# A change to a kernel

A Trainium2 kernel in Tile. Each change is traced through the code before it is run; then its result is given, and at the end why.

## The inputs

The reference program's inputs, by name, type and shape:

~~~text
x: float32 [8, 256, 56, 56]
L0_conv_w_reduce: float32 [64, 256]
L0_conv_b_reduce: float32 [64]
L0_conv_w_span: float32 [784, 64]
L0_conv_b_span: float32 [784]
L1_conv_w1: float32 [256, 256, 3, 3]
L1_conv_w2: float32 [256, 256, 3, 3]
L1_conv_g1: float32 [256]
L1_conv_b1: float32 [256]
L1_conv_g2: float32 [256]
L1_conv_b2: float32 [256]
~~~

## The kernel

This version passes the check below. Parts that the changes do not touch are left out, as marked.

~~~python
from contextlib import ExitStack
from itertools import chain
import concourse.bass as bass
import concourse.tile as tile
from concourse import mybir, bass_isa
from concourse._compat import with_exitstack
F32 = mybir.dt.float32
F32R = mybir.dt.float32r
AF = mybir.ActivationFunctionType
ALU = mybir.AluOpType
AX = mybir.AxisListType
PSUM = bass.MemoryType.PSUM
DRAM = bass.MemoryType.DRAM
SBUF = bass.MemoryType.SB
P = 128
B, C, H, W = 8, 256, 56, 56
HW = H * W
CT = C // P
K, PAD, G = 7, 3, 16
KK = K * K
CR = C // 4
GN_EPS = 1e-5
BN_EPS = 1e-5
CH = P // 2
NCQ = C // CH
GQ = G // NCQ
GP = GQ // 2
HH = H // 2
NHW = HH * W
PY, PX = 3, 8
TY, TX = 10, W // PX
NP = PY * PX
NT = 2 * (TY - 1) * TX
NE = 2 * TX
QY, QX = PY + K - 1, PX + K - 1
NQ = QY * QX
LEAD = (PY - 1) * QX + PX - 1
WL = LEAD + NQ
HQ = TY * PY + K - 1
UNITS = ((0, 3, 0), (3, 3, 0), (6, 2, 0), (8, 4, 3), (12, 4, 2), (16, 4, 3), (20, 4, 2))
NU = GP * len(UNITS)
A_COLS = (NT * NP + NE * PX) * GQ
PER_ROW = (2, 2, 2, 1, 2, 2, 1, 2, 2, 0)
NQB = 5
PLEAD = 2
ENDS = (0, TY - 2, TY - 1)
RIM_AT = 1
NCB = 4
NC = NHW // NCB
WT = 6
HT = H // 4 // 2
HR = 4 * HT
NH = HR * W
NM = HT * W
RAW = HR + 1
WP = W + 2
SCALE = 6.0
ORDER = (1, 2, 3, 4, 0, 5)
QN, QJ = 48, 3 * C // 48
QS = WT
SLOT = (0, 2, 3, 4, 5, 1)
QM, QM2 = 6, 12
@with_exitstack
def involution_tri_block_kernel(
    ctx: ExitStack, tc: tile.TileContext,
    x, x_nb, w_red, b_red, w_line, b_tile, w_all, b_all, w1, w2, g1, b1, g2, b2, grp, ident, half, rims, out,
):
    nc = tc.nc
    out = out.rearrange("b c h w -> b c (h w)")
    const = ctx.enter_context(tc.tile_pool(name="const", bufs=1))
    small = ctx.enter_context(tc.tile_pool(name="small", bufs=2))
    dram = ctx.enter_context(tc.tile_pool(name="dram", bufs=1, space=DRAM))
    def scratch(name):
        return [[dram.tile([P, HW], F32, tag=f"{name}_{b}_{t}", name=f"{name}_{b}_{t}")
                 for t in range(CT)] for b in range(B)]
    x1_d, y1_d, y2_d = scratch("x1d"), scratch("y1d"), scratch("y2d")
    wq_d = [dram.tile([P, QS * CT * 3 * C], F32, tag=f"wqd{i}", name=f"wqd{i}") for i in range(2)]
    def const_tile(shape, name):
        return const.tile(shape, F32, tag=name, name=name)
    def loaded(shape, name, src):
        t_ = const_tile(shape, name)
        nc.scalar.dma_start(t_, src)
        return t_
    grp_sb = loaded([P, P], "grp_sb", grp)
    g1_sb, b1_sb, g2_sb, b2_sb = (
        loaded([P, CT], name + "_sb", src)
        for name, src in (("g1", g1), ("b1", b1), ("g2", g2), ("b2", b2)))
    st1, st2 = (const_tile([P, CT, 2, 2 * B + 1], name) for name in ("st1", "st2"))
    nc1, nc2 = (const_tile([P, CT], name) for name in ("nc1", "nc2"))
# ... lines 90 to 92 left out
    def rstd_of(var, eps, name):
        n = var.shape[1]
        ve = small.tile([P, n], F32, tag=f"rs_ve{n}", name=f"ve_{name}")
        nc.vector.tensor_scalar(ve, var, eps, None, ALU.add)
        sq = small.tile([P, n], F32, tag=f"rs_sq{n}", name=f"sq_{name}")
        nc.scalar.activation(sq, ve, AF.Sqrt)
        r0 = small.tile([P, n], F32, tag=f"rs_r0{n}", name=f"r0_{name}")
        nc.vector.reciprocal(r0, sq)
        e = small.tile([P, n], F32, tag=f"rs_e{n}", name=f"e_{name}")
# ... lines 102 to 104 left out
        r = small.tile([P, n], F32, tag=f"rs_r{n}", name=f"r_{name}")
        nc.vector.tensor_tensor(r, r0, e, ALU.mult)
        return r
    def image_stats(st, xt, j):
        nc.vector.bn_stats(st[:, j, :], xt[:, j * NC:(j + 1) * NC])
    def group_norm_params(mv, dst, psum_tile, name, means=None):
        n = mv.shape[1]
        ps = psum_tile(f"gnp_{name}")
# ... lines 113 to 115 left out
        gm = small.tile([P, n, 2], F32, tag=f"gn_gm{n}", name=f"gm_{name}")
# ... lines 117 to 119 left out
        d = small.tile([P, n], F32, tag=f"gn_d{n}", name=f"d_{name}")
# ... lines 121 to 126 left out
        var = small.tile([P, n], F32, tag=f"gn_var{n}", name=f"var_{name}")
# ... lines 128 to 131 left out
    def batch_norm_params(stats, shift, gamma, beta, name):
        mv = small.tile([P, CT, 2], F32, tag="bn_mv", name=f"bmv_{name}")
        nc.vector.tensor_reduce(mv, stats, AX.X, ALU.add)
        nc.vector.tensor_scalar(mv, mv, 1.0 / (B * HW), None, ALU.mult)
        d = small.tile([P, CT], F32, tag="bn_d", name=f"bd_{name}")
# ... lines 137 to 146 left out
    def piece_of(pool, name):
        return pool.tile([P, (4 + QS) * QN], F32, tag="piece", bufs=2, name=f"piece_{name}")
    def paced(events):
        for r in range(max(events) + 1):
            for f in events.get(r, ()):
                f()
            yield
# ... lines 154 to 156 left out
        def col(n=1):
            n_cols[0] += n
            return cols[:, n_cols[0] - n:n_cols[0]]
# ... lines 160 to 162 left out
        held = {}
        def fetch(j):
            held[j] = piece_of(pool, name)[:, :f]
            nc.sync.dma_start(held[j], w_dram[:, j * f:(j + 1) * f])
        def seek(j):
            v = w[:, j * f:(j + 1) * f] if w is not None else held[j]
            nc.vector.tensor_reduce(mx[:, j:j + 1], v, AX.X, ALU.max)
            nc.vector.tensor_reduce(mn[:, j:j + 1], v, AX.X, ALU.min)
            if w is not None:
                nc.scalar.activation(v, v, AF.Identity, accum_out=s[:, j:j + 1])
        def add(j):
            nc.vector.tensor_reduce(s[:, j:j + 1], held.pop(j), AX.X, ALU.add)
# ... lines 175 to 184 left out
        sums, ends = col(), col(2)
# ... lines 186 to 194 left out
        ps = psum_tile(f"ends_{name}")
        nc.tensor.matmul(ps[:, P:P + 1], v[:, :P], sums, start=True, stop=True)
        nc.tensor.transpose(ps[:2, :P], ends, transposer)
        mean, top = cols[:, 0:1], mx[:, 0:1]
# ... lines 199 to 204 left out
        ps = psum_tile(f"all_{name}")
# ... lines 206 to 222 left out
        held = {}
        def part(x, k):
            return x[:, k * QN:(k + 1) * QN]
        def fetch(k):
            v = held[k] = piece_of(pool, name)
            nc.sync.dma_start(v[:, :3 * QN], w_dram[:, k * 3 * QN:(k + 1) * 3 * QN])
        def ternary(k):
            w, u = held[k][:, :3 * QN], held[k][:, 3 * QN:]
            g = u[:, :3 * QN]
            nc.vector.tensor_scalar(g, w, mean, hi, ALU.subtract, ALU.is_gt)
            nc.vector.tensor_scalar(w, w, mean, lo, ALU.subtract, ALU.is_lt)
            nc.vector.tensor_tensor(g, g, w, ALU.subtract)
            j = k % QJ
            c0, c1 = max(C, j * QN) - j * QN, min(2 * C, (j + 1) * QN) - j * QN
            if c0 < c1:
                g1 = part(u, 0)[:, c0:c1]
                nc.vector.tensor_scalar(g1, g1, 2.0, None, ALU.mult)
            nc.vector.tensor_tensor(part(w, 0), part(u, 1), part(u, 2), ALU.add)
        def planes_of(k):
            w, u = held[k][:, :3 * QN], held[k][:, 3 * QN:]
            e, f = part(w, 0), part(w, 1)
            g1, g0, g2 = (part(u, k) for k in range(3))
            nc.vector.scalar_tensor_tensor(f, g2, 4.0, g0, ALU.mult, ALU.add)
            nc.vector.tensor_tensor(part(u, 3), e, g1, ALU.add)
            nc.vector.tensor_tensor(part(u, 4), e, g1, ALU.subtract)
            nc.vector.scalar_tensor_tensor(part(u, 5), g1, 2.0, f, ALU.mult, ALU.add)
            nc.vector.scalar_tensor_tensor(part(u, 6), g1, -2.0, f, ALU.mult, ALU.add)
        def store(k):
            o = k // QJ * 3 * C + k % QJ * QN
            nc.sync.dma_start(
                bass.AP(dst[:].tensor, dst[:].offset + o,
                        [[QS * CT * 3 * C, P], [CT * 3 * C, QS], [1, QN]]),
                held.pop(k)[:, 4 * QN:])
# ... lines 256 to 261 left out
    def weights(i, k):
        w = (wqb if k in ORDER[4:] else wqa).tile([P, CT, 3, C], F32R, tag=f"wq{k}",
                                                  name=f"wq{i}_{k}")
        n = CT * 3 * C
        nc.sync.dma_start(w.rearrange("p t k o -> p (t k o)").bitcast(F32),
                          wq_d[i - 1][:, SLOT[k] * n:(SLOT[k] + 1) * n])
        return w
    def load(i, n, src_d):
        b, h = n // 2, n % 2
        raws = []
        for t in range(CT):
            raw = rawp.tile([P, RAW * W], F32, tag=f"raw{t}", name=f"raw{i}_{n}_{t}")
            r0 = h * (H - RAW)
            nc.sync.dma_start(raw, src_d[b][t][:, r0 * W:(r0 + RAW) * W])
            raws.append(raw)
        return raws
    def conv_phase(i, begun, src_d, norm, stats, shift, dst_d, follow):
        wq, raws = begun
        def temp(name, tag, bufs):
            return tmpp.tile([P, CT, HT * WP], F32, tag=tag, bufs=bufs, name=name)
        def transform(n, raws, out):
# ... lines 283 to 293 left out
            def d(k):
                return xp[:, k % 4, :, k // 4:k // 4 + HT, :].rearrange("p t r w -> p t (r w)")
            def lin(dst, x, c, y):
                nc.vector.scalar_tensor_tensor(dst, x, c, y, ALU.mult, ALU.add)
            def keep(k, r):
                hi, lo = (planes.tile([P, CT, HT * WP], F32R, tag=f"pl{j}",
                                      name=f"pl{i}_{n}_{k}_{j}") for j in range(2))
                nc.scalar.copy(hi, r)
                nc.vector.tensor_tensor(lo, r, hi.bitcast(F32), ALU.subtract)
                out[k] = [v.rearrange("p t (r w) -> p t r w", w=WP) for v in (hi, lo)]
            def tmp(name):
                return temp(f"{name}{i}_{n}", "ta", 4)
            def res(k):
                return temp(f"r{k}{i}_{n}", "tr", 4)
# ... lines 308 to 341 left out
        def statistics(n, y):
            if n == 0:
                mv = small.tile([P, CT, 2], F32, tag="sh_mv", name=f"sh_mv{i}")
                for to in range(CT):
                    st = small.tile([P, 6], F32, tag=f"sh_st{to}", name=f"sh_st{i}_{to}")
                    nc.vector.bn_stats(st, y[:, to, :NM])
                    nc.vector.bn_aggr(mv[:, to, :], st)
                nc.vector.tensor_scalar(shift, mv[:, :, 0], -1.0, None, ALU.mult)
            yield from sums(n, [y[:, to] for to in range(CT)])
        def sums(n, ys):
            for to, v in enumerate(ys):
                for j, f in enumerate((AF.Identity, AF.Square)):
                    dummy = wk.tile([P, NH], F32, tag="dummy", name=f"dummy{i}_{n}_{to}_{j}")
                    if len(v.shape) > 2:
                        dst = dummy[:, :v.shape[1] * v.shape[2]].rearrange(
                            "p (r w) -> p r w", w=v.shape[2])
                    else:
                        dst = dummy
                    nc.scalar.activation(dst, v, f, bias=shift[:, to:to + 1],
                                         accum_out=stats[:, to, j, n:n + 1])
                    yield
        def last_rows(n, y, k0, m):
            for _ in sums(n, [y[:, to].rearrange("p (r k) -> p r k", k=4 * W)
                              [:, :, k0 * W:(k0 + m) * W] for to in range(CT)]):
                pass
        def row_stats(st, y, k, j):
            for to in range(CT):
                v = y[:, to].rearrange("p (r k) -> p r k", k=4 * W)[:, :, k * W:(k + 1) * W]
                nc.vector.bn_stats(st[:, to, j], v)
        def row_sums(n, st):
            mv = st[:, :, 2, :2]
            for to in range(CT):
                nc.vector.bn_aggr(mv[:, to, :], st[:, to, :2].rearrange("p n s -> p (n s)"))
            sq = st[:, :, 2, 2]
            nc.vector.tensor_tensor(mv[:, :, 0], mv[:, :, 0], shift, ALU.add)
            nc.vector.tensor_tensor(sq, mv[:, :, 0], mv[:, :, 0], ALU.mult)
            nc.vector.tensor_tensor(mv[:, :, 1], mv[:, :, 1], sq, ALU.add)
            nc.vector.tensor_scalar(stats[:, :, :, n], mv, 2.0 * HT * W, None, ALU.mult)
        done = iter(())
        nxt, begun = {}, ({}, None)
        for _ in transform(0, raws, nxt):
# ... lines 383 to 387 left out
        for n in range(2 * B):
# ... lines 389 to 398 left out
            y = wk.tile([P, CT, NH], F32, tag="y", bufs=2, name=f"y{i}_{n}")
            yr = [y.rearrange("p o (r k w) -> p o k r w", k=4, w=W)[:, :, k] for k in range(4)]
            def row_of(k, x, c, z, op):
                for to in range(CT):
                    nc.vector.scalar_tensor_tensor(yr[k][:, to], x[:, to], c, z[:, to],
                                                   ALU.mult, op)
            def half(name):
                return wk.tile([P, CT, HT, W], F32, tag=name, name=f"{name}{i}_{n}")
            m = {}
            for k in ORDER:
                ps = ps_c.tile([P, CT, 512], F32, tag="conv", name=f"c{i}_{n}_{k}")
                for to in range(CT):
                    c, last = 0, CT * 3 * 2 - 1
                    for part in cur[k]:
                        for t in range(CT):
                            for dx in range(3):
# ... lines 415 to 417 left out
                                c += 1
                if final and follow:
                    begun[0][k] = weights(i + 1, k)
                m[k] = ps[:, :, :NM].rearrange("p o (r w) -> p o r w", w=W)
                next(done, None)
                if k in (2, 4):
                    e = half("e")
                    nc.scalar.copy(e, m[k])
                if k == 2:
                    s, d = half("s"), half("d")
# ... lines 428 to 455 left out
            for to in range(CT):
                (nc.scalar if final else nc.sync).dma_start(
                    dst_d[b][to][:, h * NH:(h + 1) * NH], y[:, to])
            done = statistics(n, y)
        return begun
    with ExitStack() as ph1:
        ps_p = ph1.enter_context(tc.tile_pool(name="ps_p", bufs=3, space=PSUM))
        ps_a = ph1.enter_context(tc.tile_pool(name="ps_a", bufs=2, space=PSUM))
        def ps_tile(name):
            return ps_p.tile([P, 2, 512], F32, tag="ps", name=name)
        def ps_one(name):
            return ps_a.tile([P, 512], F32, tag="pa", name=name)
        def ps_flat(name):
            return ps_tile(name).rearrange("p a f -> p (a f)")
        apool = ph1.enter_context(tc.tile_pool(name="apool", bufs=1))
        early = ph1.enter_context(tc.tile_pool(name="early", bufs=1))
        fix = ph1.enter_context(tc.tile_pool(name="fix", bufs=1))
        xpool = ph1.enter_context(tc.tile_pool(name="xpool", bufs=2 * NCQ - 1, side="right"))
        work = ph1.enter_context(tc.tile_pool(name="work", bufs=2))
        apool1 = ph1.enter_context(tc.tile_pool(name="apool1", bufs=1))
        def load_x(b, c, j):
            if j == 0:
                xs[b, c] = xpool.tile([P, NHW], F32, tag="x", name=f"x_{b}_{c}")
            part = slice(j * NHW // 2, (j + 1) * NHW // 2)
            nc.sync.dma_start(xs[b, c][:, part], x[b, c, :, part])
        def gn1_stats(b, c, j):
            if j == 0:
                gst1[c] = small.tile([P, NCB, 6], F32, tag="gn_st", name=f"st_{b}_{c}")
                if c == 0:
                    mvs[b] = small.tile([P, NCQ, 2], F32, tag="gn_mv", name=f"mv_{b}")
            image_stats(gst1[c], xs[b, c], j)
            if j == NCB - 1:
                nc.vector.bn_aggr(mvs[b][:, c, :], gst1[c].rearrange("p n s -> p (n s)"))
        def params(b):
            dst = small.tile([P, NCQ, 2], F32, tag="gn1", name=f"gn1_{b}")
            means = []
            yield from group_norm_params(mvs.pop(b), dst, ps_one, f"a{b}", means)
            for c in range(NCQ):
                nc.vector.tensor_scalar(
                    wrn[:, c, :].rearrange("p (i r) -> p i r", i=2),
                    wr[:, c, :].unsqueeze(1).to_broadcast([P, 2, CR]),
                    dst[:, c, 0:1], None, ALU.mult)
            scale2 = small.tile([P, NCQ, 2], F32, tag="gn1s", name=f"gn1s_{b}")
            for j in range(2):
                nc.vector.tensor_scalar(scale2[:, :, j], dst[:, :, 0], half_sb[:, j:j + 1], None,
                                        ALU.mult)
            shift = small.tile([P, NCQ], F32, tag="gn1b", name=f"gn1b_{b}")
            nc.vector.tensor_tensor(shift, dst[:, :, 1], bsum, ALU.mult)
            dg = work.tile([P, 2 * PX * (TY - 1) * TX], F32, tag="add", bufs=1,
                           name=f"dg_{b}")[:, :NCQ * P].rearrange("p (c f) -> p c f", c=NCQ)
            for c in range(NCQ):
                nc.gpsimd.tensor_scalar(dg[:, c], ident_sb, means[0][:, c, 0:1], None, ALU.mult)
            yield
            yield
            ps = ps_one(f"br_{b}")
            for c in range(NCQ):
                for i in range(2):
                    nc.tensor.matmul(ps[i * CR:(i + 1) * CR, :1], wr[:CH, c, :], dst[:CH, c, 1:2],
                                     start=(c == 0), stop=(c == NCQ - 1))
            yield
            nc.vector.tensor_tensor(brn, br, ps[:, :1], ALU.add)
            ps = ps_one(f"rim_{b}")
            nc.tensor.matmul(ps[:NQ, :NCQ * P], ones[:, :NQ], dg.rearrange("p c f -> p (c f)"),
                             start=True, stop=True)
            rim = small.tile([P, NCQ, P], F32, tag="rim", bufs=1, name=f"rim_{b}")
            nc.scalar.copy(rim[:NQ].rearrange("p c f -> p (c f)"), ps[:NQ, :NCQ * P])
            prm[b] = dst, scale2, shift, rim
        def gn2_params(b0, b1):
            yield from group_norm_params(
                mv2[:, b0:b1].rearrange("p b t s -> p (b t) s"),
                gn2h[:, b0:b1].rearrange("p b t s -> p (b t) s"), ps_one, f"gn2_{b0}")
            for h in range(2):
                rows = slice(h * CH, (h + 1) * CH)
                nc.vector.tensor_copy(gn2[rows, b0:b1], gn2h[rows, b0:b1, h::2, :])
        gst1, mvs = {}, {}
        prm, xs = {}, {}
        for c in range(NCQ):
            for j in range(2):
                load_x(0, c, j)
        def fixed(shape, name, src=None, pool=fix):
            t_ = pool.tile(shape, F32, tag=name, name=name)
            if src is not None:
                nc.scalar.dma_start(t_, src)
            return t_
        kr = [fixed([P, PX, NT + (NE if py == 0 else 0)], f"kr{py}", pool=early)
              for py in range(PY)]
        wl = fixed([P, NCQ, GP, WL], "wl", pool=early)
        bt = fixed([NQ, NCQ, GQ, NP], "bt", pool=early)
        wsum, wsx = fixed([P, G], "wsum"), fixed([P, NCQ, CH], "wsx")
        rims_sb = fixed([P, 11], "rims_sb", rims)
        bsum, ones = fixed([P, NCQ], "bsum"), fixed([P, P], "ones")
        wr, wrn = fixed([P, NCQ, CR], "wr"), fixed([P, NCQ, 2 * CR], "wrn")
        ident_sb = fixed([P, P], "ident_sb", ident)
        half_sb = fixed([P, 2], "half_sb", half)
        br, brn = fixed([P, 1], "br"), fixed([P, 1], "brn")
        for j in range(2):
            nc.scalar.dma_start(br[j * CR:(j + 1) * CR, :], b_red)
            nc.scalar.dma_start(wr[j * CH:(j + 1) * CH], w_red.rearrange("(t p) o -> p t o", p=CH))
        nc.scalar.dma_start(wl, w_line)
        nc.scalar.dma_start(bt, b_tile)
        nc.gpsimd.memset(ones, 1.0)
        nf = CT * 9 * C
        wf = apool1.tile([P, A_COLS], F32, tag="a1", name="wf")
        for j in range(2):
            o = j * nf // 2
            nc.sync.dma_start(wf[:, o:o + nf // 2], w1[:, o:o + nf // 2])
        def reduce(b, py):
            n = len(range(py, HH, PY))
            for i0 in range(0, n, TY // 2):
                m = min(TY // 2, n - i0)
                ps = ps_tile(f"pk_{b}_{py}_{i0}")
                r0 = i0 * PY + py
                for c in range(NCQ):
                    for h in range(2):
                        rows = slice(h * CH, (h + 1) * CH)
                        src = xs[b, c].rearrange("p (r w) -> p r w", w=W)
                        nc.tensor.matmul(ps[:, h, :m * W], wrn[rows, c, :],
                                         src[rows, r0:r0 + (m - 1) * PY + 1:PY, :],
                                         start=(c == 0), stop=(c == NCQ - 1))
                src = ps[:, :, :m * W].rearrange("p h (k x) -> p h x k", x=PX)
                whole = min(m, TY - 1 - i0)
                nc.scalar.activation(
                    kr[py][:, :, :NT].rearrange("p x (h k) -> p h x k", h=2)
                    [:, :, :, i0 * TX:(i0 + whole) * TX],
                    src[:, :, :, :whole * TX], AF.Identity, bias=brn)
                if whole < m:
                    nc.scalar.activation(
                        kr[py][:, :, NT:].rearrange("p x (h k) -> p h x k", h=2),
                        src[:, :, :, whole * TX:], AF.Identity, bias=brn)
        def load_q(b, c, ty):
            q = qpool.tile([P, TX, P], F32, tag="q", name=f"q_{b}_{c}_{ty}")
            nc.sync.dma_start(q[:NQ].rearrange("p k c -> p (k c)"),
                              x_nb[b, c, PY * ty * QX:PY * ty * QX + NQ, :])
            return q
        def rim_of(b, c):
            sides = work.tile([P, 2, P], F32, tag="sides", name=f"sides_{b}_{c}")
            ends = work.tile([P, 9, CH], F32, tag="ends", name=f"ends_{b}_{c}")
            rim = prm[b][3][:, c]
            for dst, k0, k1, f0, f1 in ((sides, 0, 2, 0, P), (ends[:, :3], 2, 5, 0, CH),
                                        (ends[:, 3:], 5, 11, CH, P)):
                shape = [NQ, k1 - k0, f1 - f0]
                nc.gpsimd.tensor_tensor(dst[:NQ], rims_sb[:NQ, k0:k1].unsqueeze(2).to_broadcast(shape),
                                        rim[:NQ, f0:f1].unsqueeze(1).to_broadcast(shape), ALU.mult)
            around[b, c] = sides, ends
        def fill_rim(b, c, ty):
            v = loads[b, c, ty][:NQ, ::TX - 1]
            nc.gpsimd.tensor_tensor(v, v, around[b, c][0][:NQ], ALU.add)
        def views(a):
            n = NT * GQ * NP
            return (a[:NQ, :n].rearrange("q (t f) -> q t f", t=NT),
                    a[:NQ, n:].rearrange("q (t f) -> q t f", t=NE))
        def constant(b, c):
            n = (TY - 1) * TX
            xv = xs[b, c][:, :(TY - 1) * PY * W].rearrange("p (t y w) -> p y t w", y=PY, w=W)
            scale, bias = prm[b][0][:, c, 1:2], prm[b][2][:, c:c + 1]
            for i0 in (0, 2):
                ps = ps_tile(f"ks_{b}_{c}_{i0}")
                add = work.tile([P, 2 * PX * n], F32, tag="add", bufs=1, name=f"add_{b}_{c}_{i0}")
                for i in range(2):
                    py = (i0 + i) % PY
                    k0, m = (0, n) if i0 + i < PY else (NT, TX)
                    rows = slice(i * CR, (i + 1) * CR)
                    for h in range(2):
                        nc.tensor.matmul(ps[h * CH:(h + 1) * CH, i, :PX * m], wsx[rows, c, :],
                                         kr[py][rows, :, k0 + h * m:k0 + (h + 1) * m],
                                         start=True, stop=True)
                for i in range(2):
                    py = i0 + i
                    m = n if py < PY else TX
                    v = add[:, i * PX * n:i * PX * n + PX * m].rearrange(
                        "p (t w) -> p t w", w=W)
                    nc.scalar.activation(
                        v.rearrange("p t (k x) -> p t k x", x=PX),
                        ps[:, i, :PX * m].rearrange("p (x t k) -> p t k x", x=PX, k=TX),
                        AF.Identity, bias=bias, scale=scale)
                    x_ = xv[:, py] if py < PY else xs[b, c][:, PY * (TY - 1) * W:].rearrange(
                        "p (t w) -> p t w", w=W)
                    nc.gpsimd.tensor_tensor(x_, x_, v, ALU.add)
                yield
        def generate(b, c, a):
            yield from constant(b, c)
            whole, rest = (v.rearrange("q t (g p) -> q g p t", g=GQ) for v in views(a))
            for u in range(NU):
                gp, (p0, n, na) = u // len(UNITS), UNITS[u % len(UNITS)]
                ps = ps_tile(f"pg_{b}_{c}_{u}")
                nt = NT + (NE if p0 < PX else 0)
                nv, g0 = n - na, 2 * gp
                order = list(range(nv, n)) + list(range(nv))
                for j in order:
                    py, px = (p0 + j) // PX, (p0 + j) % PX
                    o = LEAD - py * QX - px
                    for i in range(2):
                        rows = slice(i * CR, (i + 1) * CR)
                        if j < nv:
                            dst = ps[:NQ, i, j:nv * nt:nv]
                        else:
                            dst = ps[:NQ, i, j * nt:(j + 1) * nt]
                        nc.tensor.matmul(dst, wl[rows, c, gp, o:o + NQ], kr[py][rows, px, :],
                                         start=True, stop=True)
                for j in range(nv, n):
                    for i in range(2):
                        nc.scalar.activation(
                            whole[:, g0 + i, p0 + j], ps[:NQ, i, j * nt:(j + 1) * nt],
                            AF.Identity, bias=bt[:, c, g0 + i, p0 + j:p0 + j + 1])
                for dst, t0, t1 in ((whole, 0, NT), (rest, NT, nt)):
                    if t0 < t1:
                        nc.vector.tensor_tensor(
                            dst[:, g0:g0 + 2, p0:p0 + nv].rearrange("q g p t -> q g t p"),
                            ps[:NQ, :, t0 * nv:t1 * nv].rearrange("q i (t p) -> q i t p", p=nv),
                            bt[:, c, g0:g0 + 2, p0:p0 + nv].unsqueeze(2).to_broadcast(
                                [NQ, 2, t1 - t0, nv]),
                            ALU.add)
                if c == NCQ - 1 and b + 1 < B and gp == GP - 1 and p0 + n in (PX, 2 * PX, NP):
                    reduce(b + 1, (p0 + n) // PX - 1)
                yield
        def apply_row(b, c, a, ty):
            ps = ps_a.tile([P, 512], F32, tag="pa", name=f"pa_{b}_{c}_{ty}")
            q = loads.pop((b, c, ty))
            whole, rest = views(a)
            if ty < TY - 1:
                av, n, t0, t1 = whole, NP, ty * TX, (TY - 1 + ty) * TX
            else:
                av, n, t0, t1 = rest, PX, 0, TX
            for k in range(TX):
                for h, t in enumerate((t0, t1)):
                    for g in range(GP):
                        o = h * CH + g * 32
                        dst = ps[o:o + 32, k * 2 * n:(k + 1) * 2 * n]
                        src = av[:, t + k, g * 2 * n:(g + 1) * 2 * n]
                        at_end = h == (ty > 0) and ty in ENDS
                        nc.tensor.matmul(dst, q[:NQ, k, o:o + 32], src,
                                         start=True, stop=not at_end)
                        if at_end:
                            v = ENDS.index(ty) * 3 + (k > 0) + (k == TX - 1)
                            nc.tensor.matmul(dst, around[b, c][1][:NQ, v, g * 32:(g + 1) * 32], src,
                                             start=False, stop=True)
            return ps, n
        def pick_out(b, c, ty, ps, n):
            even, odd = (ps[:, :TX * 2 * n].rearrange("c (k h p) -> c k h p", k=TX, h=2)
                         [:, :, h] for h in range(2))
            inv = work.tile([P, TX, NP], F32, tag="inv", bufs=3, name=f"inv_{b}_{c}_{ty}")
            iv = inv[:, :, :n]
            scale = prm[b][1][:, c]
            nc.scalar.activation(iv, even, AF.Copy, scale=scale[:, 0:1])
            nc.vector.scalar_tensor_tensor(iv, odd, scale[:, 1:2], iv, ALU.mult, ALU.add)
            y, m = ty * PY, n // PX
            xv = xs[b, c][:, y * W:(y + m) * W].rearrange("p (y t x) -> p y t x", t=TX, x=PX)
            nc.gpsimd.tensor_tensor(
                xv, xv, iv.rearrange("p t (y x) -> p y t x", x=PX), ALU.add)
        queue = [(b, c, ty) for b in range(B) for c in range(NCQ) for ty in range(TY)]
        loads, bare, around = {}, [], {}
        def prefetch():
            if queue:
                k = queue.pop(0)
                loads[k] = load_q(*k)
                bare.append(k)
        def surround(keep=PLEAD):
            while len(bare) > keep or bare and not queue:
                fill_rim(*bare.pop(0))
        def store_x1(b, c, h):
            nc.sync.dma_start(
                x1_d[b][c // 2][c % 2 * CH:(c % 2 + 1) * CH, h * NHW:(h + 1) * NHW],
                xs[b, c][h * CH:(h + 1) * CH])
        gst = {}
        def gn2_stats(b, c, ty):
            if ty == 1:
                gst[b, c] = (small.tile([P, NCB, 6], F32, tag="gn_st2", name=f"st2_{b}_{c}"), 0)
            st, j = gst[b, c]
            while j < NCB and ((j + 1) * NC <= ty * PY * W or ty == TY):
                image_stats(st, xs[b, c], j)
                j += 1
            gst[b, c] = (st, j)
            if ty == TY:
                nc.vector.bn_aggr(mv2[:, b, c, :], st.rearrange("p n s -> p (n s)"))
        newest = {}
        def pin(start=False):
            here = nc.cur_bb.bb.instructions
            fresh = []
            for i in reversed(here):
                if newest.get("all") is i:
                    break
                fresh.append(i)
            newest["all"] = here[-1]
            for i in reversed(fresh):
                if i.engine in newest and not start:
                    tc.add_manual_dep(
                        i, newest[i.engine].name,
                        mybir.DependencyInfo(mybir.DependencyClass.NoSync,
                                             mybir.DependencyReason.DATA),
                        reason="order of the text")
                newest[i.engine] = i
        for c in range(NCQ):
            for j in range(NCB):
                gn1_stats(0, c, j)
        def matrices(m):
            return (apool if m % 2 == 0 else apool1).tile(
                [P, A_COLS], F32, tag=f"a{m % 2}", name=f"a_{m}")
        held = []
        qpool = ph1.enter_context(tc.tile_pool(name="qpool", bufs=NQB))
        pieces = ph1.enter_context(tc.tile_pool(name="pieces", bufs=1))
        for _ in range(2):
            held.append(qpool.tile([P, TX, P], F32, tag="q", name=f"sums{len(held)}"))
# ... lines 758 to 761 left out
        for dst, v in ((wsum, wv), (bsum, bv)):
# ... lines 763 to 766 left out
        for _ in params(0):
            pass
        a_next = matrices(0)
        thresholds = [pieces.tile([P, n], F32, tag=f"cols{n}", name=f"cols{n}") for n in (24, 42)]
# ... lines 771 to 773 left out
        for py in range(PY):
# ... lines 775 to 778 left out
        for _ in range(NQB):
            prefetch()
        surround(PLEAD)
        for u, _ in enumerate(generate(0, 0, a_next)):
            next(found, None)
            pin()
        for _ in found:
            pass
        quarters = [(b, c) for b in range(B) for c in range(NCQ)]
        X_AT = (0, 1, 4, 5, 7, 8, 14, 15)
        PARAMS_AT = 20
        QUANT_AT = 8
# ... lines 791 to 834 left out
        for _ in quant:
# ... lines 836 to 839 left out
        for _ in gn2_params(B - 1, B):
            pass
    with ExitStack() as ph2:
        rawp, wqa, wqb, pad, tmpp, planes, wk, ps_c = (
            ph2.enter_context(tc.tile_pool(name=name, bufs=bufs, space=space))
            for name, bufs, space in (
                ("rawp", 1, SBUF), ("wqa", 1, SBUF), ("wqb", 1, SBUF), ("pad", 1, SBUF),
                ("tmpp", 1, SBUF),
                ("planes", 8, SBUF), ("wk", 1, SBUF), ("ps_c", 4, PSUM)))
        def norm_x1(dst, src, b, t, engine):
            bias, scale = gn2[:, b, t, 1:2], gn2[:, b, t, 0:1]
            if engine is nc.scalar:
                nc.scalar.activation(dst, src, AF.Identity, bias=bias, scale=scale)
            else:
                nc.vector.tensor_scalar(dst, src, scale, bias, ALU.mult, ALU.add)
        rawp.tile([P, 16], F32, tag="space", name="space")
        begun = load(1, 0, x1_d)
        begun = {k: weights(1, k) for k in ORDER[:3]}, begun
        xp = pad.tile([P, 4, CT, HT + 1, WP], F32, tag="xp", name="xp")
        nc.gpsimd.memset(xp, 0.0)
        begun = conv_phase(1, begun, x1_d, norm_x1, st1, nc1, y1_d, True)
        sc1, bi1 = batch_norm_params(st1, nc1, g1_sb, b1_sb, "bn1")
        def norm_y1(dst, src, b, t, engine):
            bias, scale = bi1[:, t:t + 1], sc1[:, t:t + 1]
            if engine is nc.scalar:
                nc.scalar.activation(dst, src, AF.Relu, bias=bias, scale=scale)
            else:
                nc.vector.tensor_scalar(dst, src, scale, bias, ALU.mult, ALU.add)
                nc.vector.tensor_scalar(dst, dst, 0.0, None, ALU.max)
        conv_phase(2, begun, y1_d, norm_y1, st2, nc2, y2_d, False)
    sc2, bi2 = batch_norm_params(st2, nc2, g2_sb, b2_sb, "bn2")
    with ExitStack() as ph4:
        fa, fb, fc, fd = (ph4.enter_context(tc.tile_pool(name=name, bufs=1))
                          for name in ("fa", "fb", "fc", "fd"))
        homes = {"y1": (fd, fa), "y2": (fd, fb), "x1": (fd, fb, fc)}
        def home(name, j):
            k = j % len(homes[name])
            return homes[name][k].tile([P, HW], F32, tag=f"{name}{k}", name=f"{name}f_{j}")
        for j in range(B * CT):
# ... lines 879 to 882 left out
            for cols in (slice(k * f, (k + 1) * f) for k in range(n)):
                y1, y2, x1 = y1f[:, cols], y2f[:, cols], x1f[:, cols]
                for v, src in ((y1, y1_d), (y2, y2_d), (x1, x1_d)):
                    nc.sync.dma_start(v, src[b][t][:, cols])
                nc.scalar.activation(y1, y1, AF.Relu, bias=bi1[:, t:t + 1], scale=sc1[:, t:t + 1])
                nc.vector.scalar_tensor_tensor(y1, y2, sc2[:, t:t + 1], y1, ALU.mult, ALU.add)
                nc.scalar.activation(y1, y1, AF.Relu, bias=bi2[:, t:t + 1])
                nc.vector.tensor_tensor(x1, x1, y1, ALU.add)
                nc.scalar.dma_start(out[b, t * P:(t + 1) * P, cols], x1)
def kernel(x, L0_conv_w_reduce, L0_conv_b_reduce, L0_conv_w_span, L0_conv_b_span,
           L1_conv_w1, L1_conv_w2, L1_conv_g1, L1_conv_b1, L1_conv_g2, L1_conv_b2):
    import numpy as np
    import concourse.bacc as bacc
    from concourse.bass_utils import run_bass_kernel_spmd
    def per_channel(v):
        return np.ascontiguousarray(np.asarray(v).reshape(CT, P).T)
    def conv_weight(w):
        v = np.asarray(w).reshape(C, CT, P, 3, 3).transpose(2, 1, 3, 4, 0)
        return np.ascontiguousarray(
            v.reshape(P, CT, 3, QJ, QN)[:, :, [1, 0, 2]].transpose(0, 1, 3, 2, 4).reshape(P, -1))
    def by_quarter(v):
        return np.ascontiguousarray(v.reshape(B, NCQ, CH, 2, -1).transpose(0, 1, 3, 2, 4)
                                    .reshape(B, NCQ, P, -1))
    xh = np.asarray(x)
    xp = np.zeros((B, C, HQ + HH, TX * PX + K - 1), np.float32)
    xp[:, :, PAD:PAD + H, PAD:PAD + W] = xh
    s = xp.strides
    r_, x_ = np.arange(P) // QX, np.arange(P) % QX
    left, right = x_ < PAD, x_ >= QX - PAD
    top, low, low2 = r_ < PAD, r_ >= PAD + HH - PY * (TY - 2), r_ >= PAD + HH - PY * (TY - 1)
    near = np.lib.stride_tricks.as_strided(
        xp, (B, NCQ, HQ, QX, TX, 2, CH),
        (s[0], CH * s[1], s[2], s[3], PX * s[3], HH * s[2], s[1]))
    ws = np.asarray(L0_conv_w_span).reshape(NCQ, GP, 2, K, K, CR).transpose(2, 5, 0, 1, 3, 4)
    w_line = np.zeros((2, CR, NCQ, GP, WL), np.float32)
    bs = np.asarray(L0_conv_b_span).reshape(NCQ, GQ, K, K)
    w_all = np.asarray(L0_conv_w_span).reshape(G * KK, CR).T
    b_all = np.repeat(bs.transpose(1, 0, 2, 3), CH // GQ, axis=0)
    b_tile = np.zeros((QY, QX, NCQ, GQ, PY, PX), np.float32)
    for ky in range(K):
        o = LEAD + ky * QX
        w_line[..., o:o + K] = ws[..., ky, :]
        for kx in range(K):
            for py in range(PY):
                for px in range(PX):
                    b_tile[py + ky, px + kx, :, :, py, px] = bs[:, :, ky, kx]
    even = np.arange(P) // 16 % 2 == 0
    ins = {
        "x": by_quarter(xh.reshape(B, C, 2, NHW)),
        "x_nb": np.ascontiguousarray(near).reshape(B, NCQ, HQ * QX, TX * P),
        "w_red": np.ascontiguousarray(np.asarray(L0_conv_w_reduce).T),
        "b_red": np.ascontiguousarray(np.asarray(L0_conv_b_reduce).reshape(CR, 1)),
        "w_line": w_line.reshape(P, NCQ, GP, WL),
        "b_tile": b_tile.reshape(NQ, NCQ, GQ, NP),
        "w_all": np.ascontiguousarray(np.concatenate([w_all, w_all])),
        "b_all": np.ascontiguousarray(np.concatenate([b_all, b_all]).reshape(P, NCQ * KK)),
        "w1": conv_weight(L1_conv_w1),
        "w2": conv_weight(L1_conv_w2),
# ... lines 941 to 944 left out
        "grp": np.tile(np.kron(np.eye(CH // 8), np.full((8, 8), 1.0 / 16.0)),
                       (2, 2)).astype(np.float32),
        "ident": np.eye(P, dtype=np.float32),
        "half": np.stack([even, ~even], axis=1).astype(np.float32),
        "rims": np.stack([left, right] + [v for e in (top, low, low2) for v in (
            e & ~left, e, e & ~right)], axis=1).astype(np.float32),
    }
    nc = bacc.Bacc("TRN2", target_bir_lowering=False, num_devices=1)
    arrays, args = {}, []
    for name, a in ins.items():
        arrays[f"in_{name}"] = a
        args.append(nc.dram_tensor(f"in_{name}", a.shape, mybir.dt.from_np(a.dtype),
                                   kind="ExternalInput").ap())
    args.append(nc.dram_tensor("out_y", (B, C, H, W), F32, kind="ExternalOutput").ap())
    with tile.TileContext(nc) as tc:
        involution_tri_block_kernel(tc, *args)
    r = run_bass_kernel_spmd(nc, [arrays], core_ids=[0])
    return r.results[0]["out_y"]
~~~

## The check

Each version is built for the chip and then run in the instruction-level simulator with its race detector on. The run must end, and the outputs must be finite and agree with the reference within bounds. A version can fail by a data race, a semaphore race, a deadlock, NaN or inf, wrong values, a read of memory that it has not written, or a refusal by the build. The simulator fills memory that was never written with NaN and refuses most reads of bytes that still belong to an earlier tile. Tile gives a tile its slot at its first write; tiles of one tag take their slots in the order in which the code first writes them, while other ready work may be reordered; a deadlock over slots is found when the kernel is built.

## Change 1, to the kernel above

~~~diff
--- before.py
+++ after.py
@@ -34,16 +34,14 @@
 NE = 2 * TX
 QY, QX = PY + K - 1, PX + K - 1
 NQ = QY * QX
-LEAD = (PY - 1) * QX + PX - 1
-WL = LEAD + NQ
+WL = (PY - 1) * QX + PX - 1 + NQ
 HQ = TY * PY + K - 1
-UNITS = ((0, 3, 0), (3, 3, 0), (6, 2, 0), (8, 4, 3), (12, 4, 2), (16, 4, 3), (20, 4, 2))
+UNITS = ((0, 3), (3, 3), (6, 2), (8, 4), (12, 4), (16, 4), (20, 4))
 NU = GP * len(UNITS)
 A_COLS = (NT * NP + NE * PX) * GQ
 PER_ROW = (2, 2, 2, 1, 2, 2, 1, 2, 2, 0)
 NQB = 5
 PLEAD = 2
-ENDS = (0, TY - 2, TY - 1)
 RIM_AT = 1
 NCB = 4
 NC = NHW // NCB
@@ -464,7 +462,9 @@
         def ps_tile(name):
             return ps_p.tile([P, 2, 512], F32, tag="ps", name=name)
         def ps_one(name):
-            return ps_a.tile([P, 512], F32, tag="pa", name=name)
+            ps = row_ps[-1] if row_ps else ps_a.tile([P, 512], F32, tag="pa", name=name)
+            return ps[:, TX * 2 * NP:]
+        row_ps = []
         def ps_flat(name):
             return ps_tile(name).rearrange("p a f -> p (a f)")
         apool = ph1.enter_context(tc.tile_pool(name="apool", bufs=1))
@@ -501,12 +501,12 @@
                                         ALU.mult)
             shift = small.tile([P, NCQ], F32, tag="gn1b", name=f"gn1b_{b}")
             nc.vector.tensor_tensor(shift, dst[:, :, 1], bsum, ALU.mult)
-            dg = work.tile([P, 2 * PX * (TY - 1) * TX], F32, tag="add", bufs=1,
+            dg = work.tile([P, 2 * PX * (TY - 1) * TX], F32, tag="add",
                            name=f"dg_{b}")[:, :NCQ * P].rearrange("p (c f) -> p c f", c=NCQ)
             for c in range(NCQ):
                 nc.gpsimd.tensor_scalar(dg[:, c], ident_sb, means[0][:, c, 0:1], None, ALU.mult)
-            yield
-            yield
+            for _ in range(3):
+                yield
             ps = ps_one(f"br_{b}")
             for c in range(NCQ):
                 for i in range(2):
@@ -514,7 +514,8 @@
                                      start=(c == 0), stop=(c == NCQ - 1))
             yield
             nc.vector.tensor_tensor(brn, br, ps[:, :1], ALU.add)
-            ps = ps_one(f"rim_{b}")
+            yield
+            ps = ps_flat(f"rim_{b}")
             nc.tensor.matmul(ps[:NQ, :NCQ * P], ones[:, :NQ], dg.rearrange("p c f -> p (c f)"),
                              start=True, stop=True)
             rim = small.tile([P, NCQ, P], F32, tag="rim", bufs=1, name=f"rim_{b}")
@@ -542,7 +543,7 @@
         wl = fixed([P, NCQ, GP, WL], "wl", pool=early)
         bt = fixed([NQ, NCQ, GQ, NP], "bt", pool=early)
         wsum, wsx = fixed([P, G], "wsum"), fixed([P, NCQ, CH], "wsx")
-        rims_sb = fixed([P, 11], "rims_sb", rims)
+        rims_sb = fixed([P, 5], "rims_sb", rims)
         bsum, ones = fixed([P, NCQ], "bsum"), fixed([P, P], "ones")
         wr, wrn = fixed([P, NCQ, CR], "wr"), fixed([P, NCQ, 2 * CR], "wrn")
         ident_sb = fixed([P, P], "ident_sb", ident)
@@ -585,21 +586,33 @@
         def load_q(b, c, ty):
             q = qpool.tile([P, TX, P], F32, tag="q", name=f"q_{b}_{c}_{ty}")
             nc.sync.dma_start(q[:NQ].rearrange("p k c -> p (k c)"),
-                              x_nb[b, c, PY * ty * QX:PY * ty * QX + NQ, :])
+                              x_nb[b, c, (HQ - QY - PY * ty) * QX:(HQ - PY * ty) * QX, :])
             return q
         def rim_of(b, c):
             sides = work.tile([P, 2, P], F32, tag="sides", name=f"sides_{b}_{c}")
-            ends = work.tile([P, 9, CH], F32, tag="ends", name=f"ends_{b}_{c}")
+            tops = work.tile([P, 3, CH], F32, tag="tops", name=f"tops_{b}_{c}")
             rim = prm[b][3][:, c]
-            for dst, k0, k1, f0, f1 in ((sides, 0, 2, 0, P), (ends[:, :3], 2, 5, 0, CH),
-                                        (ends[:, 3:], 5, 11, CH, P)):
-                shape = [NQ, k1 - k0, f1 - f0]
+            for dst, k0, k1, f1 in ((sides, 0, 2, P), (tops, 2, 5, CH)):
+                shape = [NQ, k1 - k0, f1]
                 nc.gpsimd.tensor_tensor(dst[:NQ], rims_sb[:NQ, k0:k1].unsqueeze(2).to_broadcast(shape),
-                                        rim[:NQ, f0:f1].unsqueeze(1).to_broadcast(shape), ALU.mult)
-            around[b, c] = sides, ends
+                                        rim[:NQ, :f1].unsqueeze(1).to_broadcast(shape), ALU.mult)
+            around[b, c] = sides, tops
         def fill_rim(b, c, ty):
-            v = loads[b, c, ty][:NQ, ::TX - 1]
-            nc.gpsimd.tensor_tensor(v, v, around[b, c][0][:NQ], ALU.add)
+            q = loads[b, c, ty][:NQ]
+            sides, tops = (v[:NQ] for v in around[b, c])
+            def add(v, z):
+                nc.gpsimd.tensor_tensor(v, v, z, ALU.add)
+            if ty == 0:
+                add(q[:, ::TX - 1, :CH], tops[:, ::2])
+                add(q[:, ::TX - 1, CH:], sides[:, :, CH:])
+                add(q[:, 1:TX - 1, :CH], tops[:, 1:2].to_broadcast([NQ, TX - 2, CH]))
+            else:
+                add(q[:, ::TX - 1], sides)
+        def fill_end(b, c, ty):
+            n = (QY - (PAD + HH - PY * ty)) * QX
+            if n > 0:
+                nc.scalar.copy(loads[b, c, ty][:n, :, CH:],
+                               prm[b][3][:n, c, CH:].unsqueeze(1).to_broadcast([n, TX, CH]))
         def views(a):
             n = NT * GQ * NP
             return (a[:NQ, :n].rearrange("q (t f) -> q t f", t=NT),
@@ -610,7 +623,7 @@
             scale, bias = prm[b][0][:, c, 1:2], prm[b][2][:, c:c + 1]
             for i0 in (0, 2):
                 ps = ps_tile(f"ks_{b}_{c}_{i0}")
-                add = work.tile([P, 2 * PX * n], F32, tag="add", bufs=1, name=f"add_{b}_{c}_{i0}")
+                add = work.tile([P, 2 * PX * n], F32, tag="add", name=f"add_{b}_{c}_{i0}")
                 for i in range(2):
                     py = (i0 + i) % PY
                     k0, m = (0, n) if i0 + i < PY else (NT, TX)
@@ -636,40 +649,35 @@
             yield from constant(b, c)
             whole, rest = (v.rearrange("q t (g p) -> q g p t", g=GQ) for v in views(a))
             for u in range(NU):
-                gp, (p0, n, na) = u // len(UNITS), UNITS[u % len(UNITS)]
+                gp, (p0, n) = u // len(UNITS), UNITS[u % len(UNITS)]
                 ps = ps_tile(f"pg_{b}_{c}_{u}")
                 nt = NT + (NE if p0 < PX else 0)
-                nv, g0 = n - na, 2 * gp
-                order = list(range(nv, n)) + list(range(nv))
-                for j in order:
+                g = 2 * gp
+                parts = [(whole, 0, NT)] + ([(rest, NT, nt)] if NT < nt else [])
+                for j in range(n):
                     py, px = (p0 + j) // PX, (p0 + j) % PX
-                    o = LEAD - py * QX - px
+                    o = py * QX + px
                     for i in range(2):
                         rows = slice(i * CR, (i + 1) * CR)
-                        if j < nv:
-                            dst = ps[:NQ, i, j:nv * nt:nv]
-                        else:
-                            dst = ps[:NQ, i, j * nt:(j + 1) * nt]
+                        dst = ps[:NQ, i, j:n * nt:n] if i == 0 else ps[:NQ, i, j * nt:(j + 1) * nt]
                         nc.tensor.matmul(dst, wl[rows, c, gp, o:o + NQ], kr[py][rows, px, :],
                                          start=True, stop=True)
-                for j in range(nv, n):
-                    for i in range(2):
+                for j in range(n):
+                    for dst, t0, t1 in parts:
                         nc.scalar.activation(
-                            whole[:, g0 + i, p0 + j], ps[:NQ, i, j * nt:(j + 1) * nt],
-                            AF.Identity, bias=bt[:, c, g0 + i, p0 + j:p0 + j + 1])
-                for dst, t0, t1 in ((whole, 0, NT), (rest, NT, nt)):
-                    if t0 < t1:
-                        nc.vector.tensor_tensor(
-                            dst[:, g0:g0 + 2, p0:p0 + nv].rearrange("q g p t -> q g t p"),
-                            ps[:NQ, :, t0 * nv:t1 * nv].rearrange("q i (t p) -> q i t p", p=nv),
-                            bt[:, c, g0:g0 + 2, p0:p0 + nv].unsqueeze(2).to_broadcast(
-                                [NQ, 2, t1 - t0, nv]),
-                            ALU.add)
+                            dst[:, g + 1, p0 + j], ps[:NQ, 1, j * nt + t0:j * nt + t1],
+                            AF.Identity, bias=bt[:, c, g + 1, p0 + j:p0 + j + 1])
+                for dst, t0, t1 in parts:
+                    nc.vector.tensor_tensor(
+                        dst[:, g, p0:p0 + n].rearrange("q p t -> q t p"),
+                        ps[:NQ, 0, t0 * n:t1 * n].rearrange("q (t p) -> q t p", p=n),
+                        bt[:, c, g, p0:p0 + n].unsqueeze(1).to_broadcast([NQ, t1 - t0, n]), ALU.add)
                 if c == NCQ - 1 and b + 1 < B and gp == GP - 1 and p0 + n in (PX, 2 * PX, NP):
                     reduce(b + 1, (p0 + n) // PX - 1)
                 yield
         def apply_row(b, c, a, ty):
             ps = ps_a.tile([P, 512], F32, tag="pa", name=f"pa_{b}_{c}_{ty}")
+            row_ps[:] = [ps]
             q = loads.pop((b, c, ty))
             whole, rest = views(a)
             if ty < TY - 1:
@@ -680,15 +688,10 @@
                 for h, t in enumerate((t0, t1)):
                     for g in range(GP):
                         o = h * CH + g * 32
-                        dst = ps[o:o + 32, k * 2 * n:(k + 1) * 2 * n]
-                        src = av[:, t + k, g * 2 * n:(g + 1) * 2 * n]
-                        at_end = h == (ty > 0) and ty in ENDS
-                        nc.tensor.matmul(dst, q[:NQ, k, o:o + 32], src,
-                                         start=True, stop=not at_end)
-                        if at_end:
-                            v = ENDS.index(ty) * 3 + (k > 0) + (k == TX - 1)
-                            nc.tensor.matmul(dst, around[b, c][1][:NQ, v, g * 32:(g + 1) * 32], src,
-                                             start=False, stop=True)
+                        nc.tensor.matmul(ps[o:o + 32, k * 2 * n:(k + 1) * 2 * n],
+                                         q[:NQ, k, o:o + 32],
+                                         av[:, t + k, g * 2 * n:(g + 1) * 2 * n],
+                                         start=True, stop=True)
             return ps, n
         def pick_out(b, c, ty, ps, n):
             even, odd = (ps[:, :TX * 2 * n].rearrange("c (k h p) -> c k h p", k=TX, h=2)
@@ -703,15 +706,19 @@
             nc.gpsimd.tensor_tensor(
                 xv, xv, iv.rearrange("p t (y x) -> p y t x", x=PX), ALU.add)
         queue = [(b, c, ty) for b in range(B) for c in range(NCQ) for ty in range(TY)]
-        loads, bare, around = {}, [], {}
+        loads, bare, filled, around = {}, [], [], {}
         def prefetch():
             if queue:
                 k = queue.pop(0)
                 loads[k] = load_q(*k)
                 bare.append(k)
         def surround(keep=PLEAD):
+            for k in filled:
+                fill_end(*k)
+            filled.clear()
             while len(bare) > keep or bare and not queue:
-                fill_rim(*bare.pop(0))
+                filled.append(bare.pop(0))
+                fill_rim(*filled[-1])
         def store_x1(b, c, h):
             nc.sync.dma_start(
                 x1_d[b][c // 2][c % 2 * CH:(c % 2 + 1) * CH, h * NHW:(h + 1) * NHW],
@@ -907,9 +914,9 @@
     xp = np.zeros((B, C, HQ + HH, TX * PX + K - 1), np.float32)
     xp[:, :, PAD:PAD + H, PAD:PAD + W] = xh
     s = xp.strides
-    r_, x_ = np.arange(P) // QX, np.arange(P) % QX
+    r_, x_ = (NQ - 1 - np.arange(P)) // QX, (NQ - 1 - np.arange(P)) % QX
     left, right = x_ < PAD, x_ >= QX - PAD
-    top, low, low2 = r_ < PAD, r_ >= PAD + HH - PY * (TY - 2), r_ >= PAD + HH - PY * (TY - 1)
+    top = r_ < PAD
     near = np.lib.stride_tricks.as_strided(
         xp, (B, NCQ, HQ, QX, TX, 2, CH),
         (s[0], CH * s[1], s[2], s[3], PX * s[3], HH * s[2], s[1]))
@@ -920,16 +927,16 @@
     b_all = np.repeat(bs.transpose(1, 0, 2, 3), CH // GQ, axis=0)
     b_tile = np.zeros((QY, QX, NCQ, GQ, PY, PX), np.float32)
     for ky in range(K):
-        o = LEAD + ky * QX
-        w_line[..., o:o + K] = ws[..., ky, :]
+        o = NQ - ky * QX - K
+        w_line[..., o:o + K] = ws[..., ky, ::-1]
         for kx in range(K):
             for py in range(PY):
                 for px in range(PX):
-                    b_tile[py + ky, px + kx, :, :, py, px] = bs[:, :, ky, kx]
+                    b_tile[-1 - py - ky, -1 - px - kx, :, :, py, px] = bs[:, :, ky, kx]
     even = np.arange(P) // 16 % 2 == 0
     ins = {
         "x": by_quarter(xh.reshape(B, C, 2, NHW)),
-        "x_nb": np.ascontiguousarray(near).reshape(B, NCQ, HQ * QX, TX * P),
+        "x_nb": np.ascontiguousarray(near[:, :, ::-1, ::-1]).reshape(B, NCQ, HQ * QX, TX * P),
         "w_red": np.ascontiguousarray(np.asarray(L0_conv_w_reduce).T),
         "b_red": np.ascontiguousarray(np.asarray(L0_conv_b_reduce).reshape(CR, 1)),
         "w_line": w_line.reshape(P, NCQ, GP, WL),
@@ -946,8 +953,8 @@
                        (2, 2)).astype(np.float32),
         "ident": np.eye(P, dtype=np.float32),
         "half": np.stack([even, ~even], axis=1).astype(np.float32),
-        "rims": np.stack([left, right] + [v for e in (top, low, low2) for v in (
-            e & ~left, e, e & ~right)], axis=1).astype(np.float32),
+        "rims": np.stack([left, right, top | left, top, top | right],
+                         axis=1).astype(np.float32),
     }
     nc = bacc.Bacc("TRN2", target_bir_lowering=False, num_devices=1)
     arrays, args = {}, []
~~~

### Trace

1. Hunks in order.
- Constants: `LEAD` goes, `WL` keeps its value, `UNITS` become pairs, `ENDS` goes.
- `ps_one` returns columns from 336 of the newest row tile (`row_ps`), or of a fresh `pa` tile.
- `params`: `add` takes the default two buffers, there are more yields, and the rim matmul moves to `ps_flat`. `rim` keeps `bufs=1`.
- `rims_sb` shrinks to 5 columns.
- `load_q` slices a reversed `x_nb`. `rim_of` builds `sides` and `tops`; `fill_rim` is rewritten; `fill_end` is new.
- `constant`: `add` again has two buffers.
- `generate`: VectorE evacuates half 0, ScalarE half 1.
- `apply_row` records `row_ps` and drops the second, accumulating matmul.
- `surround` calls `fill_end` one call after `fill_rim`.
- Host: `r_`, `x_`, `w_line`, `b_tile`, `x_nb` and `rims` are reversed or reduced.

2. Indexing. NQ = 9*14 = 126 and WL = 28+7+126 = 161. Patch pixel (r, x) now sits at partition q = 125 - 14r - x. For r = py+ky and x = px+kx, `o = py * QX + px` reads line index o+q = 125 - 14ky - kx. The host writes `ws[..., ky, ::-1]` from `NQ - ky * QX - K`, which puts kx at 126 - 14ky - 7 + 6 - kx, the same index. The last slice ends at 35+126 = 161. `b_tile[-1 - py - ky, -1 - px - kx]` names the same q. These agree.

3. `load_q`: HQ = 36. At ty=0 it takes reversed rows 27..35, at ty=4 rows 15..23, at ty=9 rows 0..8. Each is 126 lines, in bounds, and maps back to original rows 3ty..3ty+8.

4. Is the padding filled the same way? At ty=0 the first half takes `top | left`, `top`, `top | right`; the second takes `sides`. For the bottom, n = (9-(31-3ty))*14: negative at ty=7, 28 at ty=8, 70 at ty=9. The old masks `low` and `low2` were r >= 7 and r >= 4, hence 2 and 5 rows, now at partitions 0..n-1. The copy covers all columns with `rim`, overwriting the side sums with the same value. The values match, and the start partition is 0.

5. `generate`: with n=4, nt=126, the highest column is 504; with n=3, nt=140, it is 420. Both fit a 512-column bank. `parts` includes `rest` whenever p0 < 8, so both target regions are written in both halves. The rest was formerly done by VectorE for both halves because `na` was 0 there. The split is complete.

6. `ps_one`: 7*2*24 = 336, leaving 176 columns. Could `start=True` there damage a row's sums? `first_mm` clears only written-bits across its bank and quadrants, not data, as the Trainium skill's PSUM page states, and each row matmul is now a single `start=True, stop=True`. The br group accumulates over four c with no yield inside, on one engine that completes matmuls in program order. Its two halves are on partitions 0-63 and 64-127. The 512-column rim product moved to `ps_flat`, which is 1024 wide. The uses inside `group_norm_params` are partly left out. The br read comes one yield after its matmul; how many rows fall between depends on the loop that is left out.

7. Space. The growth is 4032 B for `add`, less 2304*2 - 768*2 = 3072 B for `ends` to `tops`: about +960 B. Printed phase-1 pools before the change: apools 100352, early 19232, fix about 5260, xpool 43904, work 12704, qpool 17920, pieces about 4104, giving 203476. `const` and `small` add roughly 6000, some of it unseen. That leaves about 210400 after the change against about 212800. An exact total cannot be formed; no overflow is shown.

8. `fill_end` reads `prm[b][3][:n, c, CH:]`, the tile `rim_{b}` itself. Before the change, its only readers were the `rim_of(b, c)` calls, the last for c=3; the fills then used `sides` and `ends`. Who writes the next `rim`, and when in the text? `rim = small.tile([P, NCQ, P], F32, tag="rim", bufs=1, ...)` has one slot. `nc.scalar.copy(rim[:NQ]...)` in `params(b+1)` is the first write of `rim_{b+1}`, and it must wait until every reader of `rim_b` is done.

9. Text position of that write. `generate(b, 3)` calls `reduce(b + 1, 0)`, which needs `brn` from `params(b+1)`; the rim copy follows one yield later. At the latest it precedes `constant(b+1, 0)`, which reads `prm[b + 1]`, set after the copy. The two `matrices` buffers and `PER_ROW`, whose sum is 16 = 2 + NU, indicate generation one quarter ahead of application: `generate(b, 3)` beside the rows of (b,2), `generate(b+1, 0)` beside (b,3). So the copy stands no later than about row 0 of (b,3). The driving loop is left out, but `PARAMS_AT = 20`, if it counts rows, points to the start of (b,2).

10. Text position of the last readers. `load_q(0, 3, 8)` needs one of `NQB` = 5 q slots, so it comes after the use of (0,3,3). `fill_rim` for it, with `PLEAD` = 2 still bare, is later, and `fill_end` waits for the next `surround`. `fill_end(0, 3, 8)` and `fill_end(0, 3, 9)` therefore stand in the middle rows of (0,3), after the copy into `rim_1`.

11. Can anything reorder these? Both are ScalarE instructions: `nc.scalar.copy` into `rim_1`, and the later `nc.scalar.copy` in `fill_end` from `rim_0`. The printed part of `pin` adds a dependency from each instruction to the previous one of the same engine, "order of the text". The first waits for the slot of `rim_0`, held until the second has read it; the second waits for the first in ScalarE order. That is a cycle. If the copy stands beside (0,2) it also holds a `ps_p` tile, and only three exist, so later units of `generate(0, 3)` stall as well.

12. Could the handle in `prm[b]` point to the new tile? `prm` is keyed by b, so `prm[0][3]` remains `rim_0`. Nothing in the diff gives the tag a second slot or copies the value elsewhere. Other new readers, `tops` and `sides`, have two buffers and are read only in `fill_rim`.

13. Weighing. The reversed layout and PSUM sharing hold as far as printed. The single-slot `rim`, read by `fill_end` long after image 1's rim is written, is met on every schedule that follows the text, already with the first image change. The forecast is a slot deadlock found at the build; remaining doubt lies in the left-out loop.

Verdict before the run: it deadlocks (chance of passing: 8 in 100).

### Result

The version deadlocked.

~~~text
DeadlockException: Deadlock detected!
Tile rim_1_2213 (needed by I-2214, InstTensorCopy from kernel.py::522) is waiting for a slot of tag 'rim' of pool 'small' (bufs=1); all of that tag's slots are held by rim_0_285.
Tile pg_0_3_7_2290 (needed by I-2291, InstMatmult from kernel.py::663) is waiting for a slot of tag 'ps' of pool 'ps_p' (bufs=3); all of that tag's slots are held by pg_0_3_5_2221, pg_0_3_6_2235, rim_1_2211.
Tile q_0_3_1_2356 (needed by I-2357, InstDMACopy from kernel.py::588) is waiting for a slot of tag 'q' of pool 'qpool' (bufs=5); all of that tag's slots are held by q_0_2_6_1975, q_0_2_7_2085, q_0_2_8_2150, q_0_2_9_2209, q_0_3_0_2283.
If the tiles on a line above must be live at the same time, raise bufs= for their tag or give some of them another tag.
  line 966, in kernel: with tile.TileContext(nc) as tc:
~~~

## Trying a fix

Step 11 found it: rim_1's copy, I-2214, waits for the single 'rim' slot that rim_0 holds for later fill_end reads; rim_1_2211 then holds one of three 'ps' slots. Copying the bottom half into two-buffered tops in rim_of ends those reads, for 512 B against 2048 for a second rim.

~~~diff
--- before.py
+++ after.py
@@ -591,10 +591,11 @@
         def rim_of(b, c):
             sides = work.tile([P, 2, P], F32, tag="sides", name=f"sides_{b}_{c}")
-            tops = work.tile([P, 3, CH], F32, tag="tops", name=f"tops_{b}_{c}")
+            tops = work.tile([P, 4, CH], F32, tag="tops", name=f"tops_{b}_{c}")
             rim = prm[b][3][:, c]
-            for dst, k0, k1, f1 in ((sides, 0, 2, P), (tops, 2, 5, CH)):
+            for dst, k0, k1, f1 in ((sides, 0, 2, P), (tops[:, :3], 2, 5, CH)):
                 shape = [NQ, k1 - k0, f1]
                 nc.gpsimd.tensor_tensor(dst[:NQ], rims_sb[:NQ, k0:k1].unsqueeze(2).to_broadcast(shape),
                                         rim[:NQ, :f1].unsqueeze(1).to_broadcast(shape), ALU.mult)
+            nc.gpsimd.tensor_copy(tops[:NQ, 3], rim[:NQ, CH:])
             around[b, c] = sides, tops
         def fill_rim(b, c, ty):
@@ -613,5 +614,5 @@
             if n > 0:
                 nc.scalar.copy(loads[b, c, ty][:n, :, CH:],
-                               prm[b][3][:n, c, CH:].unsqueeze(1).to_broadcast([n, TX, CH]))
+                               around[b, c][1][:n, 3:4].to_broadcast([n, TX, CH]))
         def views(a):
             n = NT * GQ * NP
~~~

Only rim_of reads rim again, as before the change, so its slot can pass to rim_1 before the rows of (0,3). The slice ::2 of four planes still picks 0 and 2. The two tops buffers grow by 512 B together, to about 210900 of about 212800 by step 7's estimate. Remaining risks are that estimate, a tops lifetime that rests on the left-out loop, and a fault hidden behind the deadlock. Chance of passing: 82 in 100.

The patched version was refused by the build.

~~~text
ValueError: Not enough space for pool "pieces" with 4.03125 kb per partition, max_allocated=0 in MemoryType.SB. There was 3.6875 kb per partition left
  Pool allocated at kernel.py:763
  line 968, in kernel: involution_tri_block_kernel(tc, *args)
~~~

### A second try, on top of the first

The first patch fell short on space: the build stops at the pool "pieces", which needs 4.03125 kb, or 4128 B, with 3.6875 kb, or 3776 B, left. The missing 352 B come from that patch: the fourth plane of tops costs 256 B in each of two buffers, and without those 512 B 4288 B would be left. The message does not show whether the deadlock is gone. At least 352 B have to be found without shortening a lifetime that a left-out line may set. In pick_out, inv is written by ScalarE, updated by VectorE and read for the last time by GpSimd within one call. A third buffer of TX * NP floats, 672 B, adds only overlap, so two suffice. Making tops single would rest on where rim_of is called, likely row 1, which is not printed.

~~~diff
--- before.py
+++ after.py
@@ -698,5 +698,5 @@
             even, odd = (ps[:, :TX * 2 * n].rearrange("c (k h p) -> c k h p", k=TX, h=2)
                          [:, :, h] for h in range(2))
-            inv = work.tile([P, TX, NP], F32, tag="inv", bufs=3, name=f"inv_{b}_{c}_{ty}")
+            inv = work.tile([P, TX, NP], F32, tag="inv", bufs=2, name=f"inv_{b}_{c}_{ty}")
             iv = inv[:, :, :n]
             scale = prm[b][1][:, c]
~~~

With 672 B back, 4448 B stand against the 4128 B of "pieces", 320 B to spare. A new inv waits only for the GpSimd add of the call two before it, which is earlier in the text, so it closes no cycle. The kept first patch leaves rim_of as the only reader of rim. The risk is that scheduling, now reached, shows another deadlock or wrong values that the earlier failures hid. Chance of passing: 83 in 100.

The patched version passed the check.

The run confirms the repair as a whole: the build ends and the outputs agree in the simulator; the patched version was not run on a chip. It cures the fault, since `fill_end` reads `tops` instead of `rim`. It gives up the third `inv` buffer, an overlap that the change had left alone. The first try's "about 210900 of about 212800" was too low: the second build showed a shortage of 352 B.

## Why change 1 failed

The deciding rule is that a slot is free only after the last reader of its tile; it comes from the code and the message's slot account. Before the change only `rim_of` read `rim`; `fill_rim` used `sides`, and the second matmul of `apply_row` used `ends`.

The second fault was one of space: pools that are open together must fit in one partition. The first patch broke that rule, not the change, whose own build got past the pools.

On a chip. The build stops while the instructions are being ordered, so no program exists and nothing reaches a chip.

The trace in hindsight. The forecast was right. One remark in step 8 is false: before the change the fills used only `sides`, while `ends` was read by the second matmul of `apply_row`; the forecast does not rest on it. Steps 8 to 11 decided it. Step 10 named only (0,3,8) and (0,3,9); by the message's numbers and `surround`, the `fill_end` calls of (0,2,8) and (0,2,9) also come after the copy.

Step 9 rested on the left-out loop and a guess about `PARAMS_AT`; the message settles it, placing the copy beside generation of (0,3). Step 11's ordering edge uses `pin`, which is printed in full; its calls in the main loop are left out.

Space, left open in step 7, is settled by the second build: without the 512 B of the first patch, 4288 B would be left for the 4128 B of "pieces". The change fitted with 160 B to spare there, far less than step 7's total suggested.

To carry over. When a change gives a tile with `bufs=1` a new, later reader, compare that reader's place in the text with the next write of the same tag, especially when one engine issues both in pinned order.
